# A change to a kernel

A Trainium2 kernel in Tile for eight cores. Each change is traced through the code before it is run; then its result is given, and at the end why.

## The inputs

From the reference program:

~~~python
kernel_name = 'mk_seq_postln_d1_jaxref_r4_de4dec'
~~~

The reference program's inputs, by name, type and shape, before any split over the cores:

~~~text
L0_attn_x: bfloat16 [2, 2048, 256]
L0_attn_Wq: bfloat16 [256, 256]
L0_attn_bq: bfloat16 [256]
L0_attn_Wk: bfloat16 [256, 256]
L0_attn_bk: bfloat16 [256]
L0_attn_Wv: bfloat16 [256, 256]
L0_attn_bv: bfloat16 [256]
L0_attn_Wo: bfloat16 [256, 256]
L0_attn_bo: bfloat16 [256]
L0_ffn_gate_w: bfloat16 [8, 256]
L0_ffn_wg: bfloat16 [8, 128, 256]
L0_ffn_wu: bfloat16 [8, 128, 256]
L0_ffn_wd: bfloat16 [8, 256, 128]
L0_ffn_sg: bfloat16 [128, 256]
L0_ffn_su: bfloat16 [128, 256]
L0_ffn_sd: bfloat16 [256, 128]
~~~

## The kernel

This version passes the check below.

~~~python
import contextlib
import ml_dtypes
import numpy as np
import concourse.bass as bass
from concourse import mybir
BF = mybir.dt.bfloat16
F32 = mybir.dt.float32
ACT = mybir.ActivationFunctionType
ALU = mybir.AluOpType
AX = mybir.AxisListType
S = 2048
NQ = 512
DH = 16
EPS = 1e-5
def input_shard_spec():
    by_core = (("core_a", "core_b", "hbm"), None, None)
    return {"L0_attn_x": ("core_a", None, None), "L0_ffn_wg": by_core, "L0_ffn_wu": by_core, "L0_ffn_wd": by_core}
def _tables():
    t = np.arange(S, dtype=np.float64)
    inv = 1.0 / 10000.0 ** (np.arange(0, DH, 2, dtype=np.float64) / DH)
    fr = np.repeat(t[:, None] * inv[None, :], 2, axis=-1)
    base = (np.arange(0, DH, 2, dtype=np.float64) + 0.4 * DH) / (1.4 * DH)
    power = (t - S // 2) / 512.0
    sc = base[None, :] ** power[:, None]
    sc = np.concatenate((sc, sc), axis=-1)
    cos, sin = np.cos(fr), np.sin(fr)
    qc, qs = cos * sc / 16.0, sin * sc / 16.0
    kc, ks = cos / sc, sin / sc
    bf = ml_dtypes.bfloat16
    kt = np.zeros((128, 2, 512), np.float32)
    ko = np.zeros((4, 128, 2, 3, 128), np.float32)
    qt = np.zeros((8, 128, 2, NQ), np.float32)
    for p in range(128):
        d = p % 16
        kt[p, 0], kt[p, 1] = kc[:512, d], ks[:512, d]
        for r, tab in enumerate((kc, ks)):
            ko[:, p, r] = tab[512:, d].reshape(3, 4, 128).transpose(1, 0, 2)
        for core in range(8):
            c = core % 4
            qt[core, p, 0], qt[core, p, 1] = qc[c::4, d], qs[c::4, d]
    rot = np.zeros((128, 128), np.float32)
    for h in range(8):
        for d in range(16):
            j = 16 * h + d
            if d % 2 == 0:
                rot[j + 1, j] = -1.0
            else:
                rot[j - 1, j] = 1.0
    mask = np.ones((8, 128, 128), np.float32)
    for core in range(8):
        for i in range(32):
            mask[core, min(128, 4 * i + core % 4 + 1) :, i] = 0.0
    neg = np.zeros((4, 4, 128, 2048), np.float32)
    for core in range(4):
        for j in range(4):
            for i in range(128):
                neg[core, j, i, 512 * j + 4 * i + core + 1 :] = -3e38
    rows = np.zeros((128, 8), np.float32)
    for p in range(128):
        rows[p, p // 16] = 1.0
    hm = np.repeat(rows[:, :, None], 128, axis=2).reshape(128, 1024)
    cst = np.concatenate([np.eye(128), rot], axis=1)
    return (kt.astype(bf), ko.astype(bf), qt.astype(bf), mask.astype(bf), cst.astype(bf), hm.astype(bf), neg.astype(bf))
def kernel(tc, ins, outs):
    nc = tc.nc
    out = outs[0]
    kt_np, ko_np, qt_np, mask_np, cst_np, rows_np, neg_np = _tables()
    kt_d = nc.inline_tensor(kt_np, name="rope_k")
    ko_d = nc.inline_tensor(ko_np, name="rope_ko")
    qt_d = nc.inline_tensor(qt_np, name="rope_q")
    mask_d = nc.inline_tensor(mask_np, name="cmask")
    cst_d = nc.inline_tensor(cst_np, name="cst")
    rows_d = nc.inline_tensor(rows_np, name="rowsel")
    neg_d = nc.inline_tensor(neg_np, name="negmask")
    x = ins["L0_attn_x"]
    pid = nc.sync.partition_id()
    vpid = nc.vector.partition_id()
    with tc.sbuf_pool(name="res", bufs=1) as res, tc.sbuf_pool(name="work", bufs=2) as wk, tc.psum_pool(
        name="ps_s", bufs=2
    ) as ps_s, tc.psum_pool(name="ps_o", bufs=1) as ps_o, tc.psum_pool(name="ps_m", bufs=3) as ps_m:
        def T(shape, name, dt=BF):
            return res.tile(shape, dt, name=name)
        def W(shape, name, dt=BF, bufs=2):
            return wk.tile(shape, dt, name=name, tag=name, bufs=bufs)
        def M(shape, dt=F32):
            return ps_m.tile(shape, dt, name="mps", tag="mps")
        cst = T([128, 256], "cst_sb")
        ident = cst[:, 0:128]
        x_sb = T([128, 4, 256], "x_sb")
        x_own = T([128, 3, 256], "x_own")
        xq = [T([128, 256], f"xq{j}") for j in range(4)]
        wsb = [T([128, 2, 256], f"w{i}") for i in range(4)]
        ktab = T([128, 2, 512], "ktab")
        kown = T([128, 2, 384], "kown")
        qtab = [T([128, 2, 128], "qtab0"), T([128, 2, 128], "qtab1"), T([128, 2, 256], "qtab2")]
        cmask = T([128, 128], "cmask_sb")
        hmask = T([128, 8, 128], "hmask_sb")
        bcol = T([128, 6], "bcol")
        brow = T([1, 256], "brow")
        gw = T([8, 256], "gw")
        wmoe = [T([128, 3, 2, 128], f"wmoe{i}") for i in range(2)]
        xv = x[0].rearrange("(n k p) d -> n k p d", p=128, k=4)
        xo = x[0].rearrange("(j p c) d -> j p c d", p=128, c=4)
        wnames = ["L0_attn_Wq", "L0_attn_Wv", "L0_attn_Wk", "L0_attn_Wo"]
        wv = [ins[n][:, :].rearrange("(k p) d -> p k d", p=128) for n in wnames]
        def load_xq(j):
            nc.sync.dma_start(out=xq[j][:], in_=xo[j][:, bass.ds(pid % 4, 1), :].rearrange("p c d -> p (c d)"))
        qd = qt_d[bass.ds(pid, 1)].rearrange("a p c q -> p (a c) q")
        nc.sync.dma_start(out=x_sb[:], in_=xv[0].rearrange("k p d -> p k d"))
        nc.scalar.dma_start(out=cst[:], in_=cst_d[:])
        nc.scalar.dma_start(out=wsb[1][:], in_=wv[1])
        nc.sync.dma_start(out=wsb[0][:], in_=wv[0])
        with nc.allow_non_contiguous_dma("bias columns"):
            for i, n in enumerate(["L0_attn_bq", "L0_attn_bv", "L0_attn_bk"]):
                nc.gpsimd.dma_start(out=bcol[:, 2 * i : 2 * i + 2], in_=ins[n][:].rearrange("(k p) -> p k", p=128))
        load_xq(0)
        nc.sync.dma_start(out=ktab[:], in_=kt_d[:])
        nc.sync.dma_start(out=qtab[0][:], in_=qd[:, :, 0:128])
        nc.sync.dma_start(out=hmask[:].rearrange("p h q -> p (h q)"), in_=rows_d[:])
        nc.sync.dma_start(out=cmask[:], in_=mask_d[bass.ds(pid, 1)].rearrange("a p q -> p (a q)"))
        nc.sync.dma_start(out=wsb[2][:], in_=wv[2])
        load_xq(1)
        nc.sync.dma_start(out=qtab[1][:], in_=qd[:, :, 128:256])
        for n in range(3):
            nc.sync.dma_start(out=x_own[:, n], in_=xv[n + 1][bass.ds(pid % 4, 1)].rearrange("k p d -> p (k d)"))
        nc.sync.dma_start(out=kown[:], in_=ko_d[bass.ds(pid % 4, 1)].rearrange("a p r n t -> p (a r) (n t)"))
        for j in range(2, 4):
            load_xq(j)
        nc.sync.dma_start(out=qtab[2][:], in_=qd[:, :, 256:512])
        srcs = [[ins["L0_ffn_wg"][0], ins["L0_ffn_wu"][0], ins["L0_ffn_wd"][0]], [ins["L0_ffn_sg"][:, :], ins["L0_ffn_su"][:, :], ins["L0_ffn_sd"][:, :]]]
        for i in range(2):
            for k in range(2):
                nc.sync.dma_start(out=wmoe[i][:, k], in_=srcs[i][k].rearrange("f (c d) -> f c d", c=2))
            nc.sync.dma_start(out=wmoe[i][:, 2], in_=srcs[i][2].rearrange("(c p) f -> p c f", p=128))
        nc.sync.dma_start(out=wsb[3][:], in_=wv[3])
        nc.sync.dma_start(out=brow[:], in_=ins["L0_attn_bo"][:].rearrange("(o d) -> o d", o=1))
        nc.sync.dma_start(out=gw[:], in_=ins["L0_ffn_gate_w"][:, :])
        warm = T([1, 1], "warm", F32)
        nc.vector.memset(warm[:], 0.0)
        nc.scalar.activation(out=warm[:], in_=warm[:], func=ACT.Exp)
        ones = T([1, 128], "ones")
        nc.vector.memset(ones[:], 1.0)
        mhalf = T([128, 1], "mhalf", F32)
        nc.vector.memset(mhalf[:], -0.5)
        vaug = T([128, 4, 16, 17], "vaug")
        nc.gpsimd.memset(vaug[:, :, :, 16:17], 1.0)
        kvs = [T([128, 528], f"kvs{n}") for n in range(3)]
        for n in range(3):
            nc.gpsimd.memset(kvs[n][:, 256:528].rearrange("p (h d) -> p h d", d=17)[:, :, 16:17], 1.0)
        kvr = [T([128, 8, 528], f"kvr{n}") for n in range(3)]
        kv = [T([128, 4, 528], f"kv{n}") for n in range(3)]
        pz = [[T([128, 4 * (2 if r == 2 else 1), 128], f"pz{r}{i}") for i in range(2 if r == 2 else 4)] for r in range(1, 4)]
        for r in range(1, 4):
            for t in pz[r - 1]:
                nc.gpsimd.memset(t[:, :, 0 : 32 * r], 0.0)
        hcol = T([128, 24], "hcol", F32)
        half = T([128, 2], "half")
        nc.vector.memset(half[:], 0.0)
        nc.vector.tensor_copy(out=half[:, 0:1], in_=half[:, bass.ds(vpid // 4, 1)])
        nc.gpsimd.memset(hcol[:], 0.0)
        wz = T([128, 512], "wz")
        nc.vector.memset(wz[:], 0.0)
        def keep_warm(rhs, n, reps):
            ps = ps_o.tile([128, n], F32, name="o", tag="o")
            for _ in range(reps):
                nc.tensor.matmul(ps[:], lhsT=wz[:, 0:128], rhs=rhs, start=True, stop=True)
        wqk = [[T([128, 2, 256], f"wqk{i}{dc}") for dc in range(2)] for i in range(2)]
        bias = T([128, 2, 4], "bias", F32)
        hcount = [0]
        def H(shape, dt=F32):
            hcount[0] += 1
            if hcount[0] % 2:
                return M(shape, dt)
            return ps_s.tile(shape, dt, name="s", tag="s")
        def prep_w(i, dc, eng):
            ps = H([128, 512])
            for P in range(2):
                nc.tensor.matmul(
                    ps[:, 256 * P : 256 * P + 256], lhsT=wsb[i][:, P, 128 * dc : 128 * dc + 128], rhs=cst[:], start=True, stop=True
                )
            eng(out=wqk[i][dc][:], in_=ps[:].rearrange("p (a b) -> p a b", a=2))
        def prep_bias():
            bps = M([128, 8])
            for r in range(2):
                nc.tensor.matmul(bps[:, 4 * r : 4 * r + 4], lhsT=cst[:, 128 * r : 128 * r + 128], rhs=bcol[:, 0:4], start=True, stop=True)
            nc.vector.tensor_copy(out=bias[:].rearrange("p a b -> p (a b)"), in_=bps[:])
        wvT = T([128, 2, 256], "wvT")
        woT = T([128, 2, 256], "woT")
        def prep_wT(src, dst, eng):
            ps = M([128, 2, 256], BF)
            for dc in range(2):
                for P in range(2):
                    nc.tensor.transpose(ps[:, dc, 128 * P : 128 * P + 128], src[:, P, 128 * dc : 128 * dc + 128], ident)
            eng(out=dst[:], in_=ps[:])
        xT = T([128, 2, 512], "xT")
        xoT = T([128, 2, 384], "xoT")
        def make_xT(engs):
            for hf, eng in enumerate(engs):
                ps = H([128, 2, 256], BF)
                for jj in range(2):
                    for dc in range(2):
                        nc.tensor.transpose(ps[:, dc, 128 * jj : 128 * jj + 128], x_sb[:, 2 * hf + jj, 128 * dc : 128 * dc + 128], ident)
                eng(out=xT[:, :, 256 * hf : 256 * hf + 256], in_=ps[:])
        def make_xoT(eng):
            ps = M([128, 2, 384], BF)
            for n in range(3):
                for dc in range(2):
                    nc.tensor.transpose(ps[:, dc, 128 * n : 128 * n + 128], x_own[:, n, 128 * dc : 128 * dc + 128], ident)
            eng(out=xoT[:], in_=ps[:])
        xqT = [T([128, 2, 128], "xqT0"), T([128, 2, 128], "xqT1"), T([128, 2, 256], "xqT2")]
        def make_xqT(g, eng):
            js = ([0], [1], [2, 3])[g]
            ps = M([128, 2, 128 * len(js)], BF)
            for a, j in enumerate(js):
                for dc in range(2):
                    nc.tensor.transpose(ps[:, dc, 128 * a : 128 * a + 128], xq[j][:, 128 * dc : 128 * dc + 128], ident)
            eng(out=xqT[g][:], in_=ps[:])
        kp = [T([128, 512], f"k{P}") for P in range(2)]
        qall = [T([128, 4, 128], f"qr{P}") for P in range(2)]
        qm = [[T([128, 8, 128], f"qm{P}{j}") for j in range(4)] for P in range(2)]
        def rope_mm(i, P, r, src, ps):
            for dc in range(2):
                nc.tensor.matmul(ps, lhsT=wqk[i][dc][:, P, 128 * r : 128 * r + 128], rhs=src[:, dc], start=dc == 0, stop=dc == 1)
            return ps
        def rope_mul(i, P, r, ps, tab, n, via_act):
            tt = W([128, n], f"rt{r}_{n}")
            bb = bias[:, r, 2 * i + P : 2 * i + P + 1]
            if via_act:
                pb = W([128, n], f"rb{r}_{n}")
                nc.scalar.activation(out=pb[:], in_=ps, func=ACT.Identity, bias=bb)
                nc.vector.tensor_tensor(out=tt[:], in0=pb[:], in1=tab[:, r], op=ALU.mult)
            else:
                nc.vector.scalar_tensor_tensor(out=tt[:], in0=ps, scalar=bb, in1=tab[:, r], op0=ALU.add, op1=ALU.mult)
            return tt
        def rope(i, P, src, tab, n, dst, via_act=False, add_eng=None, big=False):
            if big:
                pss = [ps_o.tile([128, n], F32, name="o", tag="o")[:], M([128, n])[:]]
            else:
                pss = [M([128, n])[:] for r in range(2)]
            t = [rope_mul(i, P, r, rope_mm(i, P, r, src, pss[r]), tab, n, via_act) for r in range(2)]
            (add_eng or nc.vector).tensor_tensor(out=dst, in0=t[0][:], in1=t[1][:], op=ALU.add)
        def make_k(P, **kw):
            rope(1, P, xT, ktab, 512, kp[P][:], **kw)
        def make_ko(P):
            t = []
            for r in range(2):
                t.append(rope_mul(1, P, r, rope_mm(1, P, r, xoT, M([128, 384])[:]), kown, 384, r == 0))
                yield 768, 0
            for n in range(3):
                sl = slice(128 * n, 128 * n + 128)
                nc.gpsimd.tensor_tensor(out=kvs[n][:, 128 * P : 128 * P + 128], in0=t[0][:, sl], in1=t[1][:, sl], op=ALU.add)
        def make_vo():
            for ns in ((0, 1), (2,)):
                ps = M([128, len(ns), 256])
                for a, n in enumerate(ns):
                    for dc in range(2):
                        nc.tensor.matmul(ps[:, a], lhsT=xoT[:, dc, 128 * n : 128 * n + 128], rhs=wvT[:, dc], start=dc == 0, stop=dc == 1)
                for a, n in enumerate(ns):
                    nc.scalar.copy(
                        out=kvs[n][:, 256:528].rearrange("p (h d) -> p h d", d=17)[:, :, 0:16], in_=ps[:, a].rearrange("p (h d) -> p h d", d=16)
                    )
                yield 512 * len(ns), 0
        def make_q(P, g, **kw):
            n = 256 if g == 2 else 128
            q = qall[P][:, g : g + n // 128]
            rope(0, P, xqT[g], qtab[g], n, q.rearrange("p j q -> p (j q)"), **kw)
            return q
        def mask_q(P, j, eng=None):
            if True:
                src = qall[P][:, j : j + 1]
                (eng or nc.vector).tensor_tensor(out=qm[P][j][:], in0=src.to_broadcast([128, 8, 128]), in1=hmask[:], op=ALU.mult)
        def make_v(k2):
            ps = M([128, 2, 256])
            for j in range(2):
                kt = 2 * k2 + j
                for dc in range(2):
                    nc.tensor.matmul(ps[:, j], lhsT=xT[:, dc, 128 * kt : 128 * kt + 128], rhs=wvT[:, dc], start=dc == 0, stop=dc == 1)
            nc.vector.tensor_copy(out=vaug[:, 2 * k2 : 2 * k2 + 2, :, 0:16], in_=ps[:].rearrange("p j (h d) -> p j h d", d=16))
        def k_tile(P, kt):
            if kt < 4:
                return kp[P][:, 128 * kt : 128 * kt + 128]
            return kv[kt // 4 - 1][:, kt % 4, 128 * P : 128 * P + 128]
        def v_tile(kt, hd):
            if kt < 4:
                return vaug[:, kt, hd]
            return kv[kt // 4 - 1][:, kt % 4, 256 + 17 * hd : 273 + 17 * hd]
        dve, act, pool = nc.vector, nc.scalar, nc.gpsimd
        keep_warm(wz[:], 512, 8)
        prep_w(1, 0, dve.tensor_copy)
        make_xT([act.copy, dve.tensor_copy])
        prep_w(1, 1, act.copy)
        prep_bias()
        prep_w(0, 0, dve.tensor_copy)
        prep_w(0, 1, act.copy)
        make_xqT(0, act.copy)
        make_q(0, 0, big=True)
        make_k(0, via_act=True)
        mask_q(0, 0)
        make_q(1, 0, big=True)
        mask_q(1, 0)
        make_k(1, via_act=True, add_eng=pool)
        wown = T([128, 768], "wown")
        wsh = T([128, 768], "wsh")
        wall = T([128, 8, 768], "wall")
        gT = T([128, 2, 8], "gT")
        def w_gu(e, w, dc):
            t = wsh[:] if e == 8 else wall[:, e]
            return t[:, 256 * w + 128 * dc : 256 * w + 128 * dc + 128]
        def w_d(e):
            t = wsh[:] if e == 8 else wall[:, e]
            return t[:, 512:768]
        xqb = T([128, 4, 256], "xqb", F32)
        bkb = T([128, 2, 128], "bkb")
        def prep_moe(i, dst):
            ps = M([128, 6, 128], BF)
            for k in range(3):
                for dc in range(2):
                    nc.tensor.transpose(ps[:, 2 * k + dc], wmoe[i][:, k, dc], ident)
            nc.vector.tensor_scalar(
                out=dst[:, 512:768], in0=ps[:, 4:6].rearrange("p a b -> p (a b)"), scalar1=0.5, scalar2=None, op0=ALU.mult
            )
            nc.vector.tensor_copy(out=dst[:, 0:512], in_=ps[:, 0:4].rearrange("p a b -> p (a b)"))
        def prep_gate():
            ps = M([128, 2, 8], BF)
            for dc in range(2):
                nc.tensor.transpose(ps[:, dc], gw[:, 128 * dc : 128 * dc + 128], ident[0:8, 0:8])
            nc.vector.tensor_copy(out=gT[:], in_=ps[:])
        def prep_rb():
            ps = M([128, 256])
            for dc in range(2):
                nc.tensor.matmul(ps[:], lhsT=bkb[:, dc], rhs=woT[:, dc], start=dc == 0, stop=False)
            nc.tensor.matmul(ps[:], lhsT=ones[:], rhs=brow[:], start=False, stop=True)
            rb = W([128, 256], "rb", F32, bufs=1)
            nc.scalar.copy(out=rb[:], in_=ps[:])
            rbs.append(rb)
            add_rb(0, dve)
        rbs = []
        def add_rb(j, eng):
            eng.tensor_tensor(out=xqb[:, j], in0=rbs[0][:], in1=xq[j][:], op=ALU.add)
        def prep_bkb():
            for dc in range(2):
                nc.gpsimd.tensor_copy(out=bkb[:, dc], in_=bcol[:, 4 + dc : 5 + dc].to_broadcast([128, 128]))
        nc.gpsimd.tensor_copy(out=hcol[:, 8:16], in_=hmask[:, :, 0])
        done = set()
        need = []
        kincs = []
        gates = []
        def take_kv(cc):
            n = need.pop(0)
            cc.wait_inc(cc.sems[5 + n], kincs[n], acquire=[kvr[n][:]])
            ins = nc.vector.tensor_copy(out=kv[n][:], in_=kvr[n][:, bass.ds((vpid // 4) * 4, 4), :])
            gates.append(ins.ins)
            done.add(f"kv{n + 1}")
        def bg_prep(cc):
            prep_wT(wsb[2], wvT, act.copy)
            make_xqT(1, dve.tensor_copy)
            yield 768, 1
            make_v(0)
            yield 1024, 0
            make_v(1)
            yield 1024, 0
            make_xoT(act.copy)
            yield 768, 0
            for P in range(2):
                make_q(P, 1)
                mask_q(P, 1, pool if P else dve)
                yield 512, 0
            done.add("q1")
            for P in range(2):
                yield from make_ko(P)
            yield from make_vo()
            kincs.extend(
                cc.remote_dma_broadcast_einops(kvr[n][:], kvs[n][:], remote_sem=cc.sems[5 + n], repeat="R p f -> S p R f") for n in range(3)
            )
            need.extend(range(3))
            done.add("kvb")
            prep_moe(0, wown)
            inc = cc.remote_dma_broadcast_einops(wall[:], wown[:], remote_sem=cc.sems[4], repeat="R p f -> S p R f")
            yield 768, 1
            make_xqT(2, dve.tensor_copy)
            yield 512, 1
            for P in range(2):
                make_q(P, 2)
                mask_q(P, 2, dve)
                yield 1024, 1
            done.add("q2")
            prep_wT(wsb[3], woT, dve.tensor_copy)
            prep_bkb()
            yield 512, 1
            prep_rb()
            done.add("wo")
            yield 768, 1
            prep_gate()
            prep_moe(1, wsh)
            yield 800, 3
            cc.wait_inc(cc.sems[4], inc, acquire=[wall[:]])
            done.add("moe")
            for j in range(1, 4):
                add_rb(j, pool)
                yield 0, 4
            yield 0, 6
            for P in range(2):
                mask_q(P, 3, dve)
                yield 0, 6
            done.add("q3")
        fin = T([128, 3, 256], "fin")
        fin3 = T([128, 256], "fin3")
        every = [T([128, 8, 768], "every012"), T([128, 8, 256], "every3")]
        def ln_stats(src):
            st = W([128, 6], "lnst", F32)
            nc.vector.bn_stats(out=st[:], in_=src)
            mv = W([128, 2], "lnmv", F32)
            nc.vector.bn_aggr(out=mv[:], in_=st[:])
            rs = W([128, 1], "lnrs", F32)
            nc.vector.tensor_scalar(out=mv[:, 1:2], in0=mv[:, 1:2], scalar1=EPS, scalar2=None, op0=ALU.add)
            nc.gpsimd.tensor_tensor(out=rs[:], in0=mv[:, 1:2], in1=mhalf[:], op=ALU.pow)
            return mv, rs
        oner = T([128, 1], "oner")
        nc.vector.memset(oner[:], 1.0)
        def check_den(o):
            t1 = W([128, 16], "dg1")
            nc.vector.tensor_scalar(out=t1[:], in0=o[:, :, 16], scalar1=1e-25, scalar2=None, op0=ALU.is_ge)
            t2 = W([128, 16], "dg2")
            nc.vector.scalar_tensor_tensor(out=t2[:], in0=o[:, :, 16], scalar=1e25, in1=t1[:], op0=ALU.is_le, op1=ALU.mult)
            return t2
        def count_good(t2):
            ps = M([1, 16])
            nc.tensor.matmul(ps[:], lhsT=oner[:], rhs=t2[:], start=True, stop=True)
            flag = W([1, 1], "flag", mybir.dt.int32)
            nc.vector.tensor_reduce(out=flag[:], in_=ps[:], axis=AX.X, op=ALU.min)
            return flag
        def exact_attention(j, nm_, att):
            negm = kvr[0][:].rearrange("p r f -> p (r f)")
            nc.sync.dma_start(
                out=negm[:, 0 : 512 * nm_],
                in_=neg_d[bass.ds(pid % 4, 1), bass.ds(j, 1), :, 0 : 512 * nm_].rearrange("a j p q -> p (a j q)"),
            )
            with tc.For_i(0, 16) as h:
                qh = W([128, 2, 128], "xqh", bufs=1)
                for P in range(2):
                    nc.vector.tensor_scalar(
                        out=qh[:, P : P + 1], in0=qall[P][:, bass.ds(j, 1)], scalar1=hcol[:, bass.ds(h + (8 - 8 * P), 1)], scalar2=None, op0=ALU.mult
                    )
                def scores(m):
                    ps = M([128, 512])
                    for P in range(2):
                        rhs = kp[P][:] if m == 0 else kv[m - 1][:, :, 128 * P : 128 * P + 128]
                        nc.tensor.matmul(ps[:], lhsT=qh[:, P], rhs=rhs, start=P == 0, stop=P == 1)
                    sc = W([128, 512], "xsc", F32, bufs=1)
                    nc.vector.tensor_tensor(out=sc[:], in0=ps[:], in1=negm[:, 512 * m : 512 * m + 512], op=ALU.add)
                    return sc
                mx = W([128, 4], "xmx", F32, bufs=1)
                for m in range(nm_):
                    nc.vector.tensor_reduce(out=mx[:, m : m + 1], in_=scores(m)[:], axis=AX.X, op=ALU.max)
                nm = W([128, 1], "xnm", F32, bufs=1)
                nc.vector.tensor_reduce(out=nm[:], in_=mx[:, 0:nm_], axis=AX.X, op=ALU.max, negate=True)
                acc = W([128, 16, 17], "xacc", F32, bufs=1)
                nc.vector.memset(acc[:], 0.0)
                for m in range(nm_):
                    pe = W([128, 512], "xpe", bufs=1)
                    nc.scalar.activation(out=pe[:], in_=scores(m)[:], func=ACT.Exp, bias=nm[:])
                    ps = M([128, 4, 128], BF)
                    for a in range(4):
                        nc.tensor.transpose(ps[:, a], pe[:, 128 * a : 128 * a + 128], ident)
                    pT = W([128, 4, 128], "xpT", bufs=1)
                    nc.vector.tensor_copy(out=pT[:], in_=ps[:])
                    ps = M([128, 16, 17])
                    for a in range(4):
                        rhs = vaug[:, a] if m == 0 else kv[m - 1][:, a, 256:528].rearrange("p (h d) -> p h d", d=17)
                        nc.tensor.matmul(ps[:], lhsT=pT[:, a], rhs=rhs, start=a == 0, stop=a == 3)
                    nc.vector.tensor_tensor(out=acc[:], in0=acc[:], in1=ps[:], op=ALU.add)
                rd = W([128, 1], "xrd", F32, bufs=1)
                nc.vector.reciprocal(out=rd[:], in_=acc[:, 0, 16:17])
                nc.vector.tensor_scalar(
                    out=att[:].rearrange("p (h d) -> p h d", d=16)[:, bass.ds(h, 1), :], in0=acc[:, bass.ds(h, 1), 0:16],
                    scalar1=rd[:], scalar2=None, op0=ALU.mult,
                )
        good = [T([128, 48], "good012"), T([128, 16], "good3")]
        def check_den(o, dst):
            t1 = W([128, 16], "dg1")
            nc.vector.tensor_scalar(out=t1[:], in0=o[:, :, 16], scalar1=1e-25, scalar2=None, op0=ALU.is_ge)
            nc.vector.scalar_tensor_tensor(out=dst, in0=o[:, :, 16], scalar=1e25, in1=t1[:], op0=ALU.is_le, op1=ALU.mult)
        def count_good(flags):
            n = flags.shape[1]
            ps = M([1, n])
            nc.tensor.matmul(ps[:], lhsT=oner[:], rhs=flags[:], start=True, stop=True)
            flag = T([1, 1], f"flag{n}", mybir.dt.int32)
            nc.vector.tensor_reduce(out=flag[:], in_=ps[:], axis=AX.X, op=ALU.min)
            return flag
        def tail(att, resid, last, dst, acc=None):
            ps = M([128, 2, 128], BF)
            for dc in range(2):
                nc.tensor.transpose(ps[:, dc], att[:, 128 * dc : 128 * dc + 128], ident)
            aT = W([128, 2, 128], "aT")
            nc.vector.tensor_copy(out=aT[:], in_=ps[:])
            yield 256, 1
            ps = acc if last else M([128, 256])
            for dc in range(2):
                nc.tensor.matmul(ps[:], lhsT=aT[:, dc], rhs=woT[:, dc], start=dc == 0 and not last, stop=dc == 1, skip_group_check=last)
            if last:
                pre = ps
            else:
                pre = W([128, 256], "pre", F32)
                nc.vector.tensor_tensor(out=pre[:], in0=ps[:], in1=resid, op=ALU.add)
            mv, rs = ln_stats(pre[:])
            x1 = None if last else W([128, 256], "x1", F32)
            x1b = W([128, 256], "x1b")
            nc.vector.tensor_scalar(out=x1b[:], in0=pre[:], scalar1=mv[:, 0:1], scalar2=rs[:], op0=ALU.subtract, op1=ALU.mult)
            if not last:
                nc.gpsimd.tensor_scalar(out=x1[:], in0=pre[:], scalar1=mv[:, 0:1], scalar2=rs[:], op0=ALU.subtract, op1=ALU.mult)
            yield 512, 5
            ps = M([128, 2, 128], BF)
            for dc in range(2):
                nc.tensor.transpose(ps[:, dc], x1b[:, 128 * dc : 128 * dc + 128], ident)
            x1T = W([128, 2, 128], "x1T")
            nc.vector.tensor_copy(out=x1T[:], in_=ps[:])
            yield 256, 1
            while "moe" not in done:
                yield 0, 1
            lg = M([128, 8])
            for dc in range(2):
                nc.tensor.matmul(lg[:], lhsT=x1T[:, dc], rhs=gT[:, dc], start=dc == 0, stop=dc == 1)
            nmx = W([128, 1], "nmx", F32)
            nc.vector.tensor_reduce(out=nmx[:], in_=lg[:], axis=AX.X, op=ALU.max, negate=True)
            ex = W([128, 8], "ex", F32)
            sm = W([128, 1], "sm", F32)
            nc.scalar.activation(out=ex[:], in_=lg[:], func=ACT.Exp, bias=nmx[:], accum_out=sm[:])
            rc = W([128, 1], "rc", F32)
            nc.vector.reciprocal(out=rc[:], in_=sm[:])
            m8 = W([128, 8], "m8", F32)
            nc.vector.max(out=m8[:], in_=ex[:])
            kq = W([128, 8], "kq", F32)
            nc.vector.scalar_tensor_tensor(out=kq[:], in0=ex[:], scalar=m8[:, 1:2], in1=ex[:], op0=ALU.is_ge, op1=ALU.mult)
            cw = W([128, 8], "cw")
            nc.vector.tensor_scalar(out=cw[:], in0=kq[:], scalar1=rc[:], scalar2=None, op0=ALU.mult)
            cbs = W([128, 8, 128], "cbs")
            hs = W([128, 9, 128], "hs")
            def gu_mm(ps, a, e):
                for w in range(2):
                    for dc in range(2):
                        nc.tensor.matmul(ps[:, a, w], lhsT=w_gu(e, w, dc), rhs=x1T[:, dc], start=dc == 0, stop=dc == 1)
            def act_mul(ps, es):
                n = len(es)
                th = W([128, n, 128], f"th{n}", bufs=4)
                nc.scalar.activation(out=th[:], in_=ps[:, :, 0], func=ACT.Tanh, scale=0.5)
                sg = W([128, n, 128], f"sg{n}")
                nc.vector.scalar_tensor_tensor(out=sg[:], in0=th[:], scalar=1.0, in1=ps[:, :, 0], op0=ALU.add, op1=ALU.mult)
                h = hs[:, 8:9] if n == 1 else W([128, 2, 128], "h", bufs=3)[:]
                nc.vector.tensor_tensor(out=h, in0=ps[:, :, 1], in1=sg[:], op=ALU.mult)
                return h
            def weigh(e0, h):
                eng = nc.vector if last and e0 in (2, 6) else nc.gpsimd
                eng.tensor_tensor(out=hs[:, e0 : e0 + 2], in0=h, in1=cbs[:, e0 : e0 + 2], op=ALU.mult)
            def cb(q, ps):
                for a in range(4):
                    e = 4 * q + a
                    nc.tensor.matmul(ps[:, a], lhsT=cw[:, e : e + 1].to_broadcast([128, 128]), rhs=ident, start=True, stop=True)
                (nc.scalar.copy if last else nc.vector.tensor_copy)(out=cbs[:, 4 * q : 4 * q + 4], in_=ps[:])
            def slot(spare):
                if last and spare:
                    return ps_s.tile([128, 2, 2, 128], F32, name="s", tag="s")
                return M([128, 2, 2, 128])
            ps = M([128, 1, 2, 128])
            gu_mm(ps, 0, 8)
            act_mul(ps, [8])
            yield 528, 0
            hh = {}
            for e0 in range(0, 8, 2):
                ps = slot(e0 in (2, 6))
                for a in range(2):
                    gu_mm(ps, a, e0 + a)
                    if a == 0:
                        yield 512, 0
                hh[e0] = act_mul(ps, [e0, e0 + 1])
                yield 512, 0
                if e0 in (2, 4):
                    cb(e0 // 2 - 1, ps_o.tile([128, 4, 128], F32, name="o", tag="o") if last else M([128, 4, 128]))
                    yield 512, 0
                    for q in (0, 2) if e0 == 2 else (4,):
                        weigh(q, hh[q])
            weigh(6, hh[6])
            yield 0, 2
            ps = M([128, 256])
            if last:
                nc.tensor.matmul(ps[:], lhsT=ident, rhs=x1b[:], start=True, stop=False)
            order = [8, 0, 1, 2, 3, 4, 5, 6, 7]
            for e in order:
                if e in (2, 5):
                    yield 768, 0
                nc.tensor.matmul(ps[:], lhsT=hs[:, e], rhs=w_d(e), start=e == 8 and not last, stop=e == 7)
            if last:
                pre2 = ps
            else:
                pre2 = W([128, 256], "pre2", F32)
                nc.vector.tensor_tensor(out=pre2[:], in0=ps[:], in1=x1[:], op=ALU.add)
            mv, rs = ln_stats(pre2[:])
            yield 768, 0
            nc.vector.tensor_scalar(out=dst, in0=pre2[:], scalar1=mv[:, 0:1], scalar2=rs[:], op0=ALU.subtract, op1=ALU.mult)
        def redo(j, nm_):
            att = W([128, 256], "xatt", bufs=1)
            exact_attention(j, nm_, att)
            dst = fin3[:] if nm_ == 4 else fin[:, bass.ds(j, 1)].rearrange("p j d -> p (j d)")
            for _ in tail(att, xqb[:, bass.ds(j, 1)].rearrange("p j d -> p (j d)"), False, dst):
                pass
        def guard012(n):
            with tc.If(n < 128):
                with tc.For_i(0, 3) as j:
                    redo(j, 3)
        def guard3(flag):
            n = nc.values_load(flag[0:1, 0:1], min_val=0, max_val=128)
            with tc.If(n < 128):
                redo(3, 4)
        def post(j, o, cc):
            last = j == 3
            rec = W([128, 16, 1], "rec", F32)
            nc.vector.reciprocal(out=rec[:], in_=o[:, :, 16:17])
            att = W([128, 256], "att")
            nc.vector.tensor_tensor(
                out=att[:].rearrange("p (h d) -> p h d", d=16), in0=o[:, :, 0:16], in1=rec[:].to_broadcast([128, 16, 16]), op=ALU.mult
            )
            if not last:
                check_den(o, good[0][:, 16 * j : 16 * j + 16])
            yield 0, 2
            while "wo" not in done:
                yield 0, 1
            if j == 2:
                flag012.append(count_good(good[0]))
            for n, y in enumerate(tail(att, xqb[:, j], last, fin3[:] if last else fin[:, j], acc3[0] if last else None)):
                if last and n == 1:
                    check_den(o, good[1][:])
                    flag3 = count_good(good[1])
                yield y
            if last:
                guard3(flag3)
                send(cc, 3, fin3[:], every[1], [3])
        flag012 = []
        load012 = []
        acc3 = []
        def resid3():
            ps = ps_s.tile([128, 256], F32, name="s", tag="s")
            nc.tensor.matmul(ps[:], lhsT=ident, rhs=xq[3][:], start=True, stop=False, skip_group_check=True)
            for dc in range(2):
                nc.tensor.matmul(ps[:], lhsT=bkb[:, dc], rhs=woT[:, dc], start=False, stop=False, skip_group_check=True)
            nc.tensor.matmul(ps[:], lhsT=ones[:], rhs=brow[:], start=False, stop=False, skip_group_check=True)
            acc3.append(ps)
        def send(cc, sem, src, dst, js):
            inc = cc.remote_dma_broadcast_einops(dst[:], src, remote_sem=cc.sems[sem], repeat="R p f -> S p R f")
            cc.wait_inc(cc.sems[sem], inc, acquire=[dst[:]])
            for i, j in enumerate(js):
                for b in range(2):
                    (nc.scalar if b and sem else nc.sync).dma_start(
                        out=out[b, 512 * j : 512 * j + 512, :].rearrange("(p c) d -> p c d", c=4),
                        in_=dst[:, 4 * b : 4 * b + 4, 256 * i : 256 * i + 256],
                    )
        def units(j):
            res_ = []
            for m in range(j):
                for P in range(2):
                    for v in range(2):
                        for kk in range(4):
                            res_.append([(P, v, 4 * m + kk, 0, 0)])
            for P in range(2):
                for v in range(2):
                    res_.append([(P, v, 4 * j, 0, 0)])
                    res_.append([(P, v, 4 * j + 1, 1, 0), (P, v, 4 * j + 3, 3, 384)])
            for P in range(2):
                res_.append([(P, 0, 4 * j + 2, 2, 0), (P, 1, 4 * j + 2, 2, 256)])
            if j == 3:
                res_ = res_[: 4 * j] + res_[16 * j :] + res_[4 * j : 16 * j]
            return res_
        pzi = [0, 0, 0]
        def qk(j, pair):
            s = ps_s.tile([128, 2, 512], F32, name="s", tag="s")
            for u, unit in enumerate(pair):
                for i, (P, v, kt, r, c0) in enumerate(unit):
                    n = 128 - 32 * r
                    nc.tensor.matmul(
                        s[:, u, c0 : c0 + 4 * n], lhsT=k_tile(P, kt),
                        rhs=qm[P][j][:, 4 * v : 4 * v + 4, 32 * r : 128], start=i == 0, stop=i == len(unit) - 1, skip_group_check=True,
                    )
            pt = W([128, 2, 512], "pt", bufs=6)
            nc.scalar.activation(out=pt[:], in_=s[:], func=ACT.Exp)
            return pt
        def mask_pt(j, pair, pt):
            segs = []
            for u, unit in enumerate(pair):
                if unit[0][2] // 4 == j and unit[0][3] == 2:
                    dst = pz[1][pzi[1] % 2]
                    pzi[1] += 1
                    src = pt[:, u].rearrange("p (h q) -> p h q", h=8)
                    nc.vector.tensor_tensor(
                        out=dst[:, :, 64:128], in0=src, in1=cmask[:, 0:64].unsqueeze(1).to_broadcast([128, 8, 64]), op=ALU.mult
                    )
                    segs += [(P, v, kt, dst[:, 4 * i : 4 * i + 4]) for i, (P, v, kt, r, c0) in enumerate(unit)]
                    continue
                for P, v, kt, r, c0 in unit:
                    n = 128 - 32 * r
                    src = pt[:, u, c0 : c0 + 4 * n].rearrange("p (h q) -> p h q", h=4)
                    if kt // 4 == j:
                        if r == 0:
                            nc.gpsimd.tensor_tensor(
                                out=src[:, :, 0:32], in0=src[:, :, 0:32], in1=cmask[:, 0:32].unsqueeze(1).to_broadcast([128, 4, 32]), op=ALU.mult
                            )
                        else:
                            dst = pz[r - 1][pzi[r - 1] % 4]
                            pzi[r - 1] += 1
                            eng = nc.gpsimd if r == 3 else nc.vector
                            eng.tensor_tensor(
                                out=dst[:, :, 32 * r : 128], in0=src, in1=cmask[:, 0:n].unsqueeze(1).to_broadcast([128, 4, n]), op=ALU.mult
                            )
                            src = dst[:]
                    segs.append((P, v, kt, src))
            return segs
        def av(o, segs, first, last):
            for i, (P, v, kt, src) in enumerate(segs):
                for h in range(4):
                    hd = 8 * P + 4 * v + h
                    nc.tensor.matmul(
                        o[:, hd], lhsT=src[:, h], rhs=v_tile(kt, hd), start=first and i == 0 and h == 0,
                        stop=last and i == len(segs) - 1 and h == 3, skip_group_check=True,
                    )
        with tc.collective(replica_groups=[list(range(8))], shared_outs=[e[:] for e in every] + [wall[:]] + [t[:] for t in kvr], sems=8) as cc:
            steps = []
            for j in range(4):
                us = units(j)
                for a in range(0, len(us), 2):
                    steps.append((j, us[a : a + 2], a == 0, a + 2 >= len(us)))
            prep = bg_prep(cc)
            posts = []
            o_t = {}
            pend = []
            def run_av(k):
                j, first, last, segs = pend.pop(0)
                if first:
                    o_t[j] = ps_o.tile([128, 16, 17], F32, name="o", tag="o")
                av(o_t[j], segs, first, last)
                if last:
                    g = post(j, o_t[j], cc)
                    next(g)
                    posts.append([g, k + 2])
            preps = [[prep, 0]]
            credit = [0, 0]
            def pump(q, gens, k, rate):
                credit[q] = min(credit[q] + rate, 2 * rate)
                while gens and credit[q] > 0 and gens[0][1] <= k:
                    try:
                        cost, lat = next(gens[0][0])
                        credit[q] -= cost
                        gens[0][1] = k + lat
                    except StopIteration:
                        gens.pop(0)
            def until(name, k):
                while name not in done:
                    credit[1] = 1
                    preps[0][1] = 0
                    pump(1, preps, k, 1)
            hold = [0]
            def step(k, j, pair, first, last):
                if first and j >= 1:
                    until(f"q{j}", k)
                if k == len(steps) - 3:
                    load012.append(nc.values_load(flag012[0][0:1, 0:1], min_val=0, max_val=128))
                pt = qk(j, pair)
                segs = mask_pt(j, pair, pt)
                pend.append((j, first, last, segs))
                while len(pend) > 3 and k >= hold[0]:
                    fin_ = pend[0][2]
                    run_av(k)
                    if fin_:
                        hold[0] = k + 2
                pump(0, posts, k, 400 if k < 14 else 700)
                pump(1, preps, k, 1500 if k < 8 else 1000 if k < 14 else 700)
            take_at = (11, 26, 34)
            hold_at = {t + d for t in take_at for d in range(12)}
            with tc.manual_schedule(engines={mybir.EngineType.PE}):
                for k, (j, pair, first, last) in enumerate(steps):
                    if k in take_at:
                        if not need:
                            until("kvb", k)
                        take_kv(cc)
                    with contextlib.ExitStack() as order:
                        if gates and k in hold_at:
                            order.enter_context(tc.issue_after(gates[-1]))
                        step(k, j, pair, first, last)
                while pend:
                    if len(pend) == 1:
                        for g, _ in posts:
                            for _ in g:
                                pass
                        posts.clear()
                        guard012(load012[0])
                        send(cc, 0, fin[:].rearrange("p j d -> p (j d)"), every[0], range(3))
                        resid3()
                    run_av(len(steps))
            for g, _ in posts:
                for _ in g:
                    pass
~~~

## The check

Each version is built for the chip and then run in the instruction-level simulator with its race detector on. The run must end, and the outputs must be finite and agree with the reference within bounds. A version can fail by a data race, a semaphore race, a deadlock, NaN or inf, wrong values, a read of memory that it has not written, or a refusal by the build. The simulator fills memory that was never written with NaN and refuses most reads of bytes that still belong to an earlier tile. Tile gives a tile its slot at its first write; tiles of one tag take their slots in the order in which the code first writes them, while other ready work may be reordered; a deadlock over slots is found when the kernel is built.

## Change 1, to the kernel above

~~~diff
--- before.py
+++ after.py
@@ -412,8 +412,7 @@
             mv = W([128, 2], "lnmv", F32)
             nc.vector.bn_aggr(out=mv[:], in_=st[:])
             rs = W([128, 1], "lnrs", F32)
-            nc.vector.tensor_scalar(out=mv[:, 1:2], in0=mv[:, 1:2], scalar1=EPS, scalar2=None, op0=ALU.add)
-            nc.gpsimd.tensor_tensor(out=rs[:], in0=mv[:, 1:2], in1=mhalf[:], op=ALU.pow)
+            nc.gpsimd.scalar_tensor_tensor(out=rs[:], in0=mv[:, 1:2], scalar=EPS, in1=mhalf[:], op0=ALU.add, op1=ALU.pow)
             return mv, rs
         oner = T([128, 1], "oner")
         nc.vector.memset(oner[:], 1.0)
~~~

### Trace

1. There is one hunk, in `ln_stats`. It removes the VectorE `tensor_scalar` that added `EPS` in place into `mv[:, 1:2]`. It replaces the GpSimd `tensor_tensor` pow by one GpSimd `scalar_tensor_tensor` with `scalar=EPS`, `op0=ALU.add`, `op1=ALU.pow`, `in1=mhalf[:]`. Tags touched are `lnmv` and `lnrs`, both F32, shapes [128, 2] and [128, 1]. No PSUM operand, hand-written semaphore or pool size changes.

2. Arithmetic. The old pair gave `mv1 = var + EPS`, then `rs = mv1 ** mhalf`. Other calls show the form: `in0=ps, scalar=bb, in1=tab[:, r], op0=ALU.add, op1=ALU.mult` is (in0 + scalar) * in1, and `op0=ALU.is_ge, op1=ALU.mult` in `kq` fits the same reading. The new call is therefore (var + 1e-5) ** (-0.5). For var = 1 that is about 0.999995; for var = 0 it is about 316. The base stays positive, so pow makes no NaN. Swapped operands would give (-0.5) ** x, but likely the first result stands on the left, as `in0` does in the old pair. The values agree.

3. Who writes the bytes read? `mv` is written whole by `nc.vector.bn_aggr(out=mv[:], in_=st[:])`, columns 0 and 1. `mhalf` gets `nc.vector.memset(mhalf[:], -0.5)` at setup, on 128 partitions. `EPS` is an immediate, so no [P, 1] tensor needs filling. `rs` is written in full by the new instruction. No unwritten byte is read.

4. Does any reader of `mv` need column 1 with EPS added? The uses after `ln_stats` are `scalar1=mv[:, 0:1], scalar2=rs[:]` in `x1b`, in `x1` and in the last normalisation. All take column 0 only. The lost in-place update has no other consumer.

5. Ordering. Before: `bn_aggr` on VectorE, in-place add on VectorE, pow on GpSimd. Now `bn_aggr` on VectorE feeds GpSimd directly. Tile tracks the read of `mv` after its write across engines and emits the wait; `rs` to VectorE is the same edge as earlier. The removed instruction takes with it one write and its own dependencies, while no explicit wait stood there. On GpSimd, `x1` reads `rs` one Pool instruction later; core k reads its own 16 partitions, which it wrote itself, and Tile records the dependency as well.

6. Slots. `lnmv` and `lnrs` have `bufs=2`. First call of `tail` takes slot 0, the second call slot 1, the third slot 0 again after the first call's `x1b` and `x1` have read it. The first writers remain `bn_aggr` for `mv` and a GpSimd instruction for `rs`, in the same code order. The final call, with `last`, passes a PSUM `pre`; only `bn_stats` and the VectorE `tensor_scalar` read it, so GpSimd still sees SBUF only. Inside `redo` the same function runs within `tc.For_i`, and the edges are the same.

7. Could the build refuse the instruction on this engine? Every other `scalar_tensor_tensor` in the kernel is on `nc.vector`; GpSimd is used for `tensor_tensor`, including pow, and for two-operator `tensor_scalar` in `x1`. The three operands are SBUF, F32, 4-byte aligned (`mv[:, 1:2]` starts 4 bytes in), 128 partitions starting at 0. The Trainium skill forbids GpSimd PSUM operands, which do not occur here. It names `scalar_tensor_tensor` in a VectorE list about start quadrants, and all partitions here start in quadrant 0. It does not say whether Pool accepts this opcode, or pow in its second stage. This remains the one open point; no printed line decides it.

8. Scheduling on PE. `manual_schedule` covers only PE, whose sequence is untouched, and `issue_after` attaches to a VectorE copy, binding the instructions of that engine. One fewer VectorE instruction removes an edge and closes no cycle.

9. Weighing. Values, written bytes, readers, slots and order all close. The riskiest new access is the Pool read of `mv[:, 1:2]` straight after `bn_aggr`, closed by Tile's wait on that write. The remaining hazard is a refusal of the fused opcode on GpSimd, which would be met at build, before anything runs. The operands satisfy every stated rule, so passing is forecast with real doubt about that legality.

Verdict before the run: it passes the check (chance of passing: 57 in 100).

### Result

The version was refused by the build.

~~~text
ValueError: I-756: Engine Pool is invalid for TensorScalarPtr instruction. Must be DVE. A scalar_tensor_tensor runs only on the Vector engine (DVE), and the compiler refuses the program. Use nc.vector.scalar_tensor_tensor
~~~

## Trying a fix

Step 7 left this fault open: it asked whether Pool accepts this opcode. I-756 settles it: the `nc.gpsimd.scalar_tensor_tensor` in `ln_stats` becomes TensorScalarPtr, which must be on DVE. The repair needs one Pool instruction for add then pow; two-operator `tensor_scalar` is already used there for `x1`.

~~~diff
--- before.py
+++ after.py
@@ -413,5 +413,5 @@
             nc.vector.bn_aggr(out=mv[:], in_=st[:])
             rs = W([128, 1], "lnrs", F32)
-            nc.gpsimd.scalar_tensor_tensor(out=rs[:], in0=mv[:, 1:2], scalar=EPS, in1=mhalf[:], op0=ALU.add, op1=ALU.pow)
+            nc.gpsimd.tensor_scalar(out=rs[:], in0=mv[:, 1:2], scalar1=EPS, scalar2=-0.5, op0=ALU.add, op1=ALU.pow)
             return mv, rs
         oner = T([128, 1], "oner")
~~~

The patched call computes (var + 1e-5) ** (-0.5) in one Pool instruction of a form that `x1` already uses, so the refused opcode is gone. Tile still orders it after `bn_aggr` and before the readers of `rs`. `mhalf` stays written but has no reader. The remaining risk is that the build refuses pow as a second operator, since the printed Pool pow is a `tensor_tensor`. That risk is moderate. Chance of passing: 85 in 100.

The patched version was refused by the build.

~~~text
AssertionError: tensor_scalar on nc.gpsimd: op0=add and op1=pow must each be one of bypass, add, subtract, mult, max, min, is_equal, is_gt, is_ge, is_le, is_lt, the Pool engine's TENSOR_SCALAR op set (neuron-cc: NCC_IXCG966 "Instruction engine check failed (Pool)"; a bit-vector op pair is a Vector-engine-only form there, NCC_IBIR766). not_equal and the bit-vector ops run on nc.vector.tensor_scalar; divide, pow, mod and abs_max on neither engine's tensor_scalar
~~~

### A second try, on top of the first

The first try cured I-756, but its patch fell short: the new call is refused in turn. The message concerns `tensor_scalar` on `nc.gpsimd` in `ln_stats` with `op0=add` and `op1=pow`. Pool's TENSOR_SCALAR set holds add and not pow, and pow is on neither engine's `tensor_scalar`. The first version passed with pow as a Pool `tensor_tensor` against `mhalf[:]`. The change took that form away when it fused the two operations, and neither fused Pool form builds. The repair has to give pow its `tensor_tensor` back while the add stays off VectorE and `mv` stays unmodified, as the change wanted. A Pool `tensor_scalar` adds `EPS` to `mv[:, 1:2]` into `rs`, and a Pool `tensor_tensor` raises `rs` in place to `mhalf[:]`. No other printed pow exists.

~~~diff
--- before.py
+++ after.py
@@ -413,5 +413,6 @@
             nc.vector.bn_aggr(out=mv[:], in_=st[:])
             rs = W([128, 1], "lnrs", F32)
-            nc.gpsimd.tensor_scalar(out=rs[:], in0=mv[:, 1:2], scalar1=EPS, scalar2=-0.5, op0=ALU.add, op1=ALU.pow)
+            nc.gpsimd.tensor_scalar(out=rs[:], in0=mv[:, 1:2], scalar1=EPS, scalar2=None, op0=ALU.add)
+            nc.gpsimd.tensor_tensor(out=rs[:], in0=rs[:], in1=mhalf[:], op=ALU.pow)
             return mv, rs
         oner = T([128, 1], "oner")
~~~

Add is in the set that the message lists, and the `tensor_tensor` pow on Pool has passed before. Both Pool instructions cover the same 128 partitions from 0, so each core reads only its own share of `rs`, and Tile records the dependency. `lnrs` keeps two slots and one tile per call. The in-place write matches element by element. Only a further Pool rule on the one-operator form could refuse it, which is unlikely. Chance of passing: 95 in 100.

The patched version passed the check.

The run confirms that Pool takes the `EPS` add as a one-operator `tensor_scalar` and the pow as a `tensor_tensor`; the patched version was not run on a chip. The patch cures the fault for the check and adds no wait by hand. It gives up the fusion, leaving two Pool instructions, but keeps the add off VectorE. The first try's "The repair needs one Pool instruction" is false: two passed.

## Why change 1 failed

Two rules decide the case, and both come from the build's messages. A `scalar_tensor_tensor` runs only on VectorE, whatever its operands. Pow is in neither engine's `tensor_scalar`, so the one-instruction form of the first try was refused as well.

Before the change, the add and the pow were separate instructions, and the pow was a two-input `nc.gpsimd.tensor_tensor` against `mhalf[:]`, a form that Pool accepts.

On a chip. The build refuses this version, so no program exists and nothing reaches a chip.

The trace in hindsight. Step 7 reached the right place and noted that every other `scalar_tensor_tensor` is on `nc.vector`, but left the point open, and step 9 then forecast a pass because the operands met every stated rule. Pool's acceptance of `tensor_tensor` pow and two-operator `tensor_scalar` does not extend to another opcode, nor, as the first try showed, does pow in one opcode extend to the other. The passing kernel gave the hint: it kept the `EPS` addition separate from the Pool pow.

Step 5 is inexact: `x1` reads `rs` on Pool only after the first `ln_stats` call of a `tail` that is `not last`; after the second call, and in the `last` tail, no such instruction exists. Step 6 is also inexact: `tail` calls `ln_stats` twice, so each call of `tail` takes both slots of `lnmv` and `lnrs`, and the `redo(3, 4)` in `guard3` runs `tail` under `tc.If` alone, outside any `tc.For_i`; its conclusion that the slots and first writers are unchanged stands. Steps 3, 4 and 8 hold, and so does the result of step 2.

To carry over. When a change moves or fuses work onto GpSimd, check the opcode against the engine, and each operator against that opcode's set there, not only the operands: by the messages `scalar_tensor_tensor` runs only on VectorE, and pow is in neither engine's `tensor_scalar`.
